# A change to a kernel

A Trainium2 kernel in raw Bass. Each change is traced through the code before it is run; then its result is given, and at the end why.

## The inputs

From the reference program:

~~~python
kernel_name = 'mk_xattn_ffn_d2_seqx_r4_5405a5'
~~~

The reference program's inputs, by name, type and shape:

~~~text
x: float32 [16, 100, 512]
ctx_512: float32 [16, 361, 128]
L0_xattn_Wq: float32 [2048, 512]
L0_xattn_w_kc_q: float32 [16, 128, 384]
L0_xattn_w_kc_kv: float32 [16, 128, 128]
L0_xattn_W_qr: float32 [16, 384, 64]
L0_xattn_W_kr: float32 [16, 128, 64]
L0_xattn_Wo: float32 [512, 2048]
L0_ffn_w_gate_up: float32 [4096, 512]
L0_ffn_w_proj: float32 [512, 2048]
L1_xattn_Wq: float32 [512, 512]
L1_xattn_Wkv_expand: float32 [1024, 128]
L1_xattn_Wout: float32 [512, 512]
L1_ffn_gate_weight: float32 [32, 512]
L1_ffn_gate_up_proj: float32 [32, 384, 512]
L1_ffn_down_proj: float32 [32, 512, 192]
L1_ffn_layer_alpha: float32 []
~~~

## The kernel

This version passes the check below. Parts that the changes do not touch are left out, as marked.

~~~python
from contextlib import ExitStack
import numpy as np
import concourse.bass as bass
from concourse import mybir
ALU = mybir.AluOpType
ACT = mybir.ActivationFunctionType
AX = mybir.AxisListType.X
F32 = mybir.dt.float32
F16 = mybir.dt.float16
BF16 = mybir.dt.bfloat16
P = 128
BATCH, SEQ, DIM = 16, 100, 512
TOK = BATCH * SEQ
KT = DIM // P
CB = 4
CH = CB * SEQ
NCH = BATCH // CB
KEYS, DC = 361, 128
KEYT = [128, 128, KEYS - 256]
HEADS, HK, DCQ, RD = 16, 128, 384, 64
GROUPS = HEADS // 4
ROWS = HEADS * SEQ
FIRST_TILE = (0, 4, 7, 10, -(-ROWS // P))
HID = 4 * DIM
HT = HID // P
QG = 64
HD = DIM // HEADS
NEXP, INTER, TOPK, TAU = 32, 192, 8, 0.05
PAIRS = NEXP // 2
LN_EPS = 1e-5
RMS_EPS = float(np.finfo(np.float32).eps)
MASKED = -1e30
class Steps:
    def __init__(self, core, name, per=1, depth=0):
        self.sem, self.per, self.depth = core.sem(name), per, depth
    def start(self, engine):
        engine.sem_inc(self.sem, self.per * self.depth)
    def after(self, n, part=None):
        return n * self.per + self.depth * self.per + (self.per if part is None else part)
    def room(self, n):
        return n * self.per + self.per
class Slots:
    def __init__(self, core, name, slots, per, depth=0):
        self.of = [Steps(core, f"{name}{p}", per, depth) for p in range(slots)]
    def start(self, engine):
        for s in self.of:
            s.start(engine)
    def __getitem__(self, p):
        return self.of[p]
class Core:
    def __init__(self, nc, whole):
        self.nc, self.whole = nc, whole
        self.sems, self.early = whole, []
    def sem(self, name):
        handle = self.sems.enter_context(self.nc.semaphore(name))
        if self.sems is not self.whole:
            self.early.append(handle)
        return handle
    def first_stage(self):
        self.sems = self.first = ExitStack()
    def others(self):
        self.sems = self.whole
    def clear_first(self, sp):
        for handle in self.early:
            sp.sem_clear(handle)
# ... lines 66 to 71 stand in the diff
    nc, made = core.nc, core.made
    n = [0]
    def alone(ins):
        n[0] += 1
        ins.then_inc(made, 1)
        pool.wait_ge(made, n[0])
    def identity():
        alone(nc.gpsimd.memset(core.ident[:, :], 0.0))
        alone(nc.gpsimd.affine_select(out=core.ident[:, :], in_=core.ident[:, :], compare_op=ALU.not_equal,
                                      fill=1.0, base=0, pattern=[[-1, P]], channel_multiplier=1))
        assert n[0] == IDENT_MADE
    def columns(first, last):
        for e in range(first, last):
            alone(nc.gpsimd.memset(core.descend[:, e:e + 1], float(NEXP - e)))
    def others():
        alone(nc.gpsimd.memset(core.unseen[:, :, :], 0.0))
        alone(nc.gpsimd.memset(core.ones[:, :], 1.0))
        alone(nc.gpsimd.memset(core.gsum[:, :], 0.0))
        alone(nc.gpsimd.affine_select(out=core.unseen[:, :, :], in_=core.unseen[:, :, :], compare_op=ALU.is_ge,
                                      fill=1.0, base=0, pattern=[[0, 4], [-1, SEQ]], channel_multiplier=1))
        alone(nc.gpsimd.tensor_scalar(core.causal[:, :, :], core.unseen[:, :, :], MASKED, None, ALU.mult))
        for g in range(P // QG):
            alone(nc.gpsimd.memset(core.gsum[g * QG:(g + 1) * QG, g * QG:(g + 1) * QG], 1.0))
        alone(nc.gpsimd.tensor_copy(core.ident_b[:, :], core.ident[:, :]))
    return identity, columns, others
IDENT_MADE = 2
C_SCALE, KR_SCALE, N_SCALE = 256.0, 16.0, 16.0
QR_DOWN = 16.0
QP_DOWN = C_SCALE / QR_DOWN * KR_SCALE
class LayerNorm:
    def __init__(self, core, ctx, tag, group, banks=2):
        self.core, self.group, self.tag = core, group, tag
        self.stat, self.small = Steps(core, f"{tag}_stats", per=group), Steps(core, f"{tag}_small", per=12)
        self.rooted, self.normed = Steps(core, f"{tag}_rooted"), Steps(core, f"{tag}_normed")
        self.turned, self.hi = Steps(core, f"{tag}_turned", depth=2), Steps(core, f"{tag}_hi")
        self.lo = Steps(core, f"{tag}_lo", depth=max(banks, 1))
        self.st = core.sb(ctx, f"{tag}_st", [SEQ, group, 6], F32)
        self.t = core.sb(ctx, f"{tag}_t", [SEQ, 10, group], F32)
        if banks:
            self.take_buffers(ctx, banks)
    def take_buffers(self, ctx, banks):
        self.nb, self.lo.depth = banks, banks
        self.h = self.core.sb(ctx, f"{self.tag}_h", [SEQ, 2, DIM], F32)
        self.ps = self.core.banks(ctx, f"{self.tag}_ps", banks)
    def regroup(self, group):
        self.group = self.stat.per = group
    def moments(self, dve, b, j):
        row = self.core.x_rows[:, bass.ds(b, 1), :].rearrange("p b f -> p (b f)")
        self.core.nc.vector.bn_stats(self.st[:, bass.ds(j, 1), :].rearrange("p j f -> p (j f)"), row
                                     ).then_inc(self.stat.sem, 1)
    def cols(self, ap, b):
        return ap[:, :, bass.ds(b * SEQ, SEQ)]
    def sums(self, p):
        return self.ps[p % self.nb][:, 0:KT * SEQ].rearrange("p (k s) -> p k s", k=KT)
    def statistics(self, dve, g, taken=False):
        if not taken:
            for j in range(self.group):
                self.moments(dve, g * self.group + j, j)
        self.before_root(dve, g)
        self.after_root(dve, g)
    def counted(self, dve, g, steps):
        def done(ins):
            steps[0] += 1
            ins.then_inc(self.small.sem, 1)
            dve.wait_ge(self.small.sem, self.small.after(g, steps[0]))
        return done
    def before_root(self, dve, g):
        nc, st = self.core.nc, self.st[:, 0:self.group, :]
        mean_sum, diff, m2, mean, d2, var = (self.t[:, k, 0:self.group] for k in range(6))
        done = self.counted(dve, g, [0])
        dve.wait_ge(self.stat.sem, self.stat.after(g))
        done(nc.vector.tensor_tensor(mean_sum, st[:, :, 1], st[:, :, 4], ALU.add))
        done(nc.vector.tensor_tensor(diff, st[:, :, 1], st[:, :, 4], ALU.subtract))
        done(nc.vector.tensor_tensor(m2, st[:, :, 2], st[:, :, 5], ALU.add))
        done(nc.vector.tensor_scalar(mean, mean_sum, 0.5, None, ALU.mult))
        done(nc.vector.tensor_tensor(d2, diff, diff, ALU.mult))
        done(nc.vector.scalar_tensor_tensor(var, d2, DIM / 4.0, m2, ALU.mult, ALU.add))
        done(nc.vector.tensor_scalar(var, var, 1.0 / DIM, LN_EPS, ALU.mult, ALU.add))
    def after_root(self, dve, g):
        nc = self.core.nc
# ... lines 152 to 162 left out
    def norm(self, dve, b, p, j, use=None, t=None):
# ... lines 164 to 176 left out
    def high(self, act, b, p, use=None):
        act.wait_ge(self.turned.sem, self.turned.after(b if use is None else use))
        self.core.nc.scalar.activation(self.cols(self.core.hT_hi, b), self.sums(p), ACT.Copy).then_inc(self.hi.sem, 1)
    def low(self, dve, b, p, use=None):
# ... lines 181 to 193 left out
def prepare(core, w):
    nc = core.nc
    core.gate = (w["gateT"], w["alpha"])
# ... lines 197 to 211 left out
    with ExitStack() as ctx:
# ... lines 213 to 237 left out
        with nc.Block() as block:
            @block.sync
            def _(sp):
# ... lines 241 to 280 left out
            def _(pool):
# ... lines 282 to 306 left out
            def _(pe):
# ... lines 308 to 349 left out
            def _(act):
# ... lines 351 to 393 left out
            def _(dve):
# ... lines 395 to 454 left out
        self.nc, self.core, D = core.nc, core, self.D
# ... lines 456 to 510 left out
def attention0(core, w_ternary, ln_next):
# ... lines 512 to 531 left out
    with ExitStack() as ctx:
        kvp = core.sb(ctx, "kvp", [P, 2, 4, 3, DC], F16)
        qr = core.sb(ctx, "qr", [P, 2, 2, CH], F16)
# ... lines 535 to 538 left out
        oT = core.sb(ctx, "oT", [P, 2, CH], F32)
# ... lines 540 to 544 left out
        sbank = ctx.enter_context(nc.psum_tensor("s_banks", [P, 4, 512], F32))
# ... lines 546 to 548 left out
        def q_bank(c, hp):
            return sbank[:, 0, 0:CH] if c else tb[hp % 2][:, 0:CH]
# ... lines 551 to 555 left out
        def sums_at(u):
            return tb[1][:, :] if u % 2 else sbank[:, 1, :]
# ... lines 558 to 566 left out
        def banks_of(k):
            return sbank[:, k:k + 2, 0:CH].rearrange("p e (b s) -> p e b s", b=CB)
        def place_of(c, u):
            return c * KT + u // D, u % D
        with nc.Block() as block:
            @block.sync
            def _(sp):
# ... lines 574 to 597 left out
            def _(pe):
                def queries(c, hp):
# ... lines 600 to 609 left out
                    for j, (w, a, k) in enumerate(terms):
                        last = nc.tensor.matmul(q_bank(c, hp), w[:, k, m], a[:, k, c * CH:(c + 1) * CH],
                                                start=(j == 0), stop=(j == len(terms) - 1))
                    last.then_inc(qr_sum.sem, 1)
                def against_keys(c, hp):
# ... lines 615 to 623 left out
                    for j, (w, part) in enumerate(terms):
                        for e in range(2):
                            r = slice(e * RD, (e + 1) * RD)
                            last = nc.tensor.matmul(sbank[:, k_banks(c, hp) + e, 0:CH], w[r, hp, :],
                                                    qr[r, hp % 2, part, :], start=(j == 0), stop=(j == 2))
                    last.then_inc(qp_sum.sem, 1)
                def scores(c, s, e):
# ... lines 631 to 639 left out
                    for i, n in halves(s, e):
                        at = (FIRST_TILE[g] + i) * P
                        for j, (a, k) in enumerate(((0, 2), (1, 2), (0, 3))):
                            last = nc.tensor.matmul(
                                sbank[0:n, i, 0:KEYS], qp[:, a, bi, at:at + n],
# ... lines 645 to 678 left out
                def output(c, i, first=0, last=HALF):
# ... lines 680 to 687 left out
                    for j in range(first, last):
# ... lines 689 to 694 left out
                        op = nc.tensor.matmul(ob[m % 2][:, 0:CH], w[:, h, f], cT[:, a, :, h * SEQ:(h + 1) * SEQ],
# ... lines 696 to 766 left out
            def _(act):
# ... lines 768 to 777 left out
                def exps(c, s, e):
# ... lines 779 to 784 left out
                    for i, n in tiles:
                        nc.scalar.activation(pr[0:n, s % 3, i, :], sbank[0:n, i, 0:KEYS], ACT.Exp,
# ... lines 787 to 799 left out
                def copy_out(c, m):
                    act.wait_ge(o_sum.sem, o_sum.after(c * KT + m))
                    nc.scalar.activation(oT[:, m % 2, :], ob[m % 2][:, 0:CH], ACT.Copy).then_inc(o_copied.sem, 1)
# ... lines 803 to 853 left out
            def _(pool):
# ... lines 855 to 863 left out
            def _(dve):
# ... lines 865 to 878 left out
                def peaks(c, s, e):
# ... lines 880 to 882 left out
                    nc.vector.tensor_reduce(small[0:n, s % 3, 0, first:last], sbank[0:n, first:last, 0:KEYS],
# ... lines 884 to 970 left out
class ExpertSplit:
    D = 4
    def __init__(self, core, ctx):
        self.core, self.nc, D = core, core.nc, self.D
# ... lines 975 to 1012 left out
    def lo(self, dve, c, j):
        dve.wait_ge(self.hi_done.sem, self.hi_done.after(c * SPLITS + j))
        for (f, o), (_, hi) in zip(self.areas(j, 1), self.areas(j, 0)):
# ... lines 1016 to 1024 left out
def norm_and_load(core, ln):
    core.first_norm = ln
    core.up_parts = [core.up_in] + [core.sem(f"up_weights_in{g}") for g in range(1, HT // 4)]
    with ExitStack() as ctx:
        ln.take_buffers(ctx, 2)
        with core.nc.Block() as block:
            @block.sync
            def _(sp):
# ... lines 1033 to 1039 left out
            def _(dve):
# ... lines 1041 to 1044 left out
            def _(pe):
# ... lines 1046 to 1049 left out
            def _(act):
# ... lines 1051 to 1058 left out
def ffn0(core, t):
# ... lines 1060 to 1069 left out
    core.split_gu = nc.dram_tensor("split_gu", [PAIRS, P, KT, 2 * 2 * 2 * INTER], F16, kind="Internal").ap()
    core.split_d = nc.dram_tensor("split_d", [PAIRS, P, 2, 3 * DIM], F16, kind="Internal").ap()
    with ExitStack() as ctx:
        es = ExpertSplit(core, ctx)
        sg = core.sb(ctx, "sg", [P, 2, CH], F32)
        hf = core.sb(ctx, "hf", [P, 2, CH], F32)
        sq = core.sb(ctx, "sq", [P, 3, CH], F32)
        tot = sq[:, 2, :]
        hh = core.sb(ctx, "hid", [P, 2, HT, CH], F16)
        dT = core.sb(ctx, "dT", [P, 2, CH], F32)
# ... lines 1080 to 1092 left out
        with nc.Block() as block:
            @block.sync
            def _(sp):
# ... lines 1096 to 1117 left out
            def _(pe):
                def up(c, t):
# ... lines 1120 to 1125 left out
                    for ps, mt in ((g_ps[t % 2], t), (u_ps[t % 2], HT + t)):
                        for k in range(KT):
                            for a in (core.hT_hi, core.hT_lo):
                                last = nc.tensor.matmul(ps[:, 0:CH], weights(mt, k), a[:, k, bass.ds(c * CH, CH)],
# ... lines 1130 to 1139 left out
                def down(c, m):
                    pe.wait_ge(core.down_in, 16)
                    pe.wait_ge(d_copied.sem, d_copied.room(c * KT + m))
                    for k in range(HT):
                        if m == 0 and (k == 0 or k >= HT - 4):
                            pe.wait_ge(lo.sem, lo.after(c * HT + (k or HT - 5)))
                        for a in range(2):
                            last = nc.tensor.matmul(d_ps[m % 2][:, 0:CH],
# ... lines 1148 to 1182 left out
            def _(act):
# ... lines 1184 to 1186 left out
                def gate(c, t):
# ... lines 1188 to 1190 left out
                    nc.scalar.activation(sg[:, t % 2, :], g_ps[t % 2][:, 0:CH], ACT.Silu).then_inc(gated.sem, 1)
# ... lines 1192 to 1202 left out
                def chunk(c, before):
# ... lines 1204 to 1219 left out
                    for m in range(KT):
                        act.wait_ge(d_sum.sem, d_sum.after(c * KT + m))
                        nc.scalar.activation(dT[:, m % 2, :], d_ps[m % 2][:, 0:CH], ACT.Copy).then_inc(d_copied.sem, 1)
# ... lines 1223 to 1232 left out
            def _(dve):
# ... lines 1234 to 1239 left out
                def product(c, t):
# ... lines 1241 to 1245 left out
                    nc.vector.scalar_tensor_tensor(hf[:, t % 2, :], sg[:, t % 2, :], H_SCALE, u_ps[t % 2][:, 0:CH],
# ... lines 1247 to 1353 left out
HQ = HEADS // KT
OWN = HQ - 1
LAG = 2
LAST = BATCH + LAG + 4
NORM2_FROM = 2
# ... lines 1359 to 1365 left out
def outs_at(s):
    return [pair_at(s, LAG, BATCH + LAG - 1)] if pair_at(s, LAG, BATCH + LAG - 1) else []
def norms_at(s):
    return [pair_at(s, LAG + 2, BATCH + LAG + 1)] if pair_at(s, LAG + 2, BATCH + LAG + 1) else []
def sums_at(s):
    return [c for c in range(NCH) if s == (BATCH, BATCH, BATCH + 2, BATCH + LAG + 3)[c]]
def bank_uses():
    order = [("qk", 0, j) for j in range(QK)] + [("v", 0)]
    for s in range(LAST):
        b, c, i = s - LAG, s // CB + 1, s % CB
        old = 0 <= b < BATCH
        if old:
            order += [("turn", b, j) for j in range(HQ)]
# ... lines 1379 to 1382 left out
        if old:
# ... lines 1384 to 1386 left out
        if 0 <= s - NORM2_FROM < CB:
            order += [("ln2", BATCH - CB + s - NORM2_FROM)]
        for k, m in outs_at(s):
            order += [("out", k, m), ("out", k, m + 1), ("rows", k, m), ("rows", k, m + 1)]
        for k, j in norms_at(s):
            order += [("ln", k * CB + j), ("ln", k * CB + j + 1)]
    return order
def attention1(core, ln_all):
# ... lines 1395 to 1397 left out
    core.mask = core.hT_lo[0:SEQ, 0, 0:BATCH * NEXP].rearrange("p (b e) -> p b e", e=NEXP)
# ... lines 1399 to 1401 left out
    scored, peak, scaled = Steps(core, "scored1"), Steps(core, "peak1"), Steps(core, "peak1_scaled")
    powered, shifted = Steps(core, "exp1", per=KT * OWN + 1), Steps(core, "shifted1")
    totalled, inverse, weighed = Steps(core, "totals1"), Steps(core, "inverse1"), Steps(core, "weighed1")
    turned, p_hi = Steps(core, "turned1", per=HQ), Steps(core, "p1_hi", per=HQ)
# ... lines 1406 to 1413 left out
    core.xtab = nc.dram_tensor("xtab", [TOK, XCOLS], F32, kind="Internal").ap()
    core.acc = [nc.dram_tensor(f"acc{k}", [TOK, DIM], F32, kind="Internal").ap() for k in range(NACC)]
# ... lines 1416 to 1422 left out
    with ExitStack() as ctx:
# ... lines 1424 to 1426 left out
        qT = core.sb(ctx, "qT", [P, 2, 2, KT, CH], F16)
        kT = core.sb(ctx, "kT", [P, 2, 2, KT, CH], F16)
# ... lines 1429 to 1432 left out
        aT = core.sb(ctx, "aT", [P, 2, 2, KT, CH], F16)
        oT = core.sb(ctx, "oT1", [P, 2, CH], F32)
# ... lines 1435 to 1439 left out
        def spare(k, at, *shape):
            n = 2 * int(np.prod(shape))
            ap = core.hT_lo[0:SEQ, k, at:at + n].bitcast(F32)
            return ap.rearrange("p (b e) -> p b e", e=shape[1]) if len(shape) == 2 else ap
# ... lines 1444 to 1446 left out
        core.gate_parts = pg, comb, t8, kept8, over_total, factor
# ... lines 1448 to 1457 left out
        sbank = ctx.enter_context(nc.psum_tensor("s1_banks", [P, HQ, 512], F32))
# ... lines 1459 to 1467 left out
        def group(ap, j):
            return ap.rearrange("p (m j) k -> p j m k", j=HQ)[:, j]
        def own(ap):
            return ap.rearrange("p (m j) k -> p j m k", j=HQ)[:, OWN:HQ]
        def own_of(row):
            return row.rearrange("p (m j) -> p j m", j=HQ)[:, OWN:HQ]
        with nc.Block() as block:
            @block.sync
            def _(sp):
# ... lines 1477 to 1484 left out
                for k in range(NCH):
                    for m in range(KT):
                        sp.wait_ge(tb.sem(("rows", k, m)), tb.after(("rows", k, m)))
                    sp.dma_start(core.acc[0][k * CH:(k + 1) * CH, :].rearrange("(b s) d -> s b d", s=SEQ),
# ... lines 1489 to 1498 left out
            def _(pe):
# ... lines 1500 to 1507 left out
                def project_qk(c, j):
# ... lines 1509 to 1512 left out
                    m, s = slice((j % KT) * P, (j % KT + 1) * P), slice(c * CH, (c + 1) * CH)
# ... lines 1514 to 1518 left out
                    sum_up(bank[:, 0:CH], terms).then_inc(j_sum.sem, 1)
                def project_v(b):
                    bank = take(("v", b))
                    s = slice(b * SEQ, (b + 1) * SEQ)
                    terms = [(lat[:, a, s], wkv[:, w, 1, :]) for w, a in ((0, 0), (0, 1), (1, 0))]
                    sum_up(bank[0:SEQ, :], terms).then_inc(j_sum.sem, 1)
                def scores(b):
                    c, s = b // CB, slice(b % CB * SEQ, (b % CB + 1) * SEQ)
                    if b % CB == 0:
                        for j in (KT - 1, QK - 1):
                            pe.wait_ge(tb.sem(("qk", c, j)), tb.after(("qk", c, j)))
                    for j in range(HQ):
                        if b and j < OWN:
                            pe.wait_ge(powered.sem, powered.after(b - 1, KT * (j + 1)))
                        elif b:
                            pe.wait_ge(shifted.sem, shifted.after(b - 1))
                        nc.tensor.matmul(sbank[0:SEQ, j, 0:CH], core.ident_b[0:SEQ, 0:SEQ],
                                         core.causal[:, :, :].rearrange("p h k -> p (h k)"),
                                         start=True, stop=False, skip_group_check=True)
                    for m in range(KT):
                        for i, (a, k) in enumerate(((0, 0), (1, 0), (0, 1))):
                            for j in range(HQ):
                                r = slice(32 * j, 32 * j + 32)
                                last = nc.tensor.matmul(sbank[0:SEQ, j, m * SEQ:(m + 1) * SEQ], qT[r, c % 2, a, m, s],
                                                        kT[r, c % 2, k, m, s], start=False, stop=(i == 2),
                                                        skip_group_check=True)
                    last.then_inc(scored.sem, 1)
                def turn(b, j):
                    if j == 0:
                        pe.wait_ge(weighed.sem, weighed.after(b))
                    bank = take(("turn", b, j))
                    for m in range(KT):
                        last = nc.tensor.transpose(bank[0:SEQ, m * SEQ:(m + 1) * SEQ], pr[:, b % 3, HQ * m + j, :],
                                                   core.ident[0:SEQ, 0:SEQ])
                    last.then_inc(turned.sem, 1)
                def values(b):
                    pb = take(("values", b))
                    pe.wait_ge(tb.sem(("v", b)), tb.after(("v", b)))
                    for j in range(HQ):
                        pe.wait_ge(tb.sem(("turn", b, j)), tb.after(("turn", b, j)))
                    for m in range(KT):
                        for i, (w, a) in enumerate(((0, 0), (0, 1), (1, 0))):
                            for j in range(HQ):
                                n = HQ * m + j
                                last = nc.tensor.matmul(pb[32 * j:32 * j + 32, m * SEQ:(m + 1) * SEQ],
                                                        v[:, b % 4, w, n * HD:(n + 1) * HD], pT[:, a, n, :],
                                                        start=(i == 0), stop=(i == 2), skip_group_check=True)
                    last.then_inc(pv.sem, 1)
                def output(k, m):
                    pe.wait_ge(tb.sem(("values", k * CB + CB - 1)), tb.after(("values", k * CB + CB - 1)))
                    bank = take(("out", k, m))
                    terms = [(wo[:, w, n, m * P:(m + 1) * P], aT[:, k % 2, a, n, :]) for n in range(KT)
                             for w, a in ((0, 0), (0, 1), (1, 0))]
                    sum_up(bank[:, 0:CH], terms).then_inc(o_sum.sem, 1)
                def output_rows(k, m):
                    pe.wait_ge(tb.sem(("out", k, m)), tb.after(("out", k, m)))
                    bank = take(("rows", k, m))
                    for bi in range(CB):
                        last = nc.tensor.transpose(bank[0:SEQ, bi * P:(bi + 1) * P],
                                                   oT[:, m % 2, bi * SEQ:(bi + 1) * SEQ], core.ident[:, :])
                    last.then_inc(o_turned.sem, 1)
                def norm_turn(b):
                    pe.wait_ge(ln.normed.sem, ln.normed.after(b))
                    bank = take(("ln", b))
                    for k in range(KT):
                        last = nc.tensor.transpose(bank[:, k * SEQ:(k + 1) * SEQ], h[:, b % HB, k * P:(k + 1) * P],
                                                   core.ident[0:SEQ, 0:SEQ])
                    last.then_inc(ln.turned.sem, 1)
                def norm2_turn(b):
                    pe.wait_ge(ln2.normed.sem, ln2.normed.after(b - (BATCH - CB)))
                    bank = take(("ln2", b))
                    for k in range(KT):
                        last = nc.tensor.transpose(bank[:, k * SEQ:(k + 1) * SEQ], h[:, b % 2, k * P:(k + 1) * P],
                                                   core.ident[0:SEQ, 0:SEQ])
                    last.then_inc(ln2.turned.sem, 1)
                def logit_sums(c):
                    pe.wait_ge(powered.sem, powered.after(BATCH - 1, KT))
                    for b in range(c * CB, (c + 1) * CB):
                        pe.wait_ge(tb.sem(("ln", b)), tb.after(("ln", b)))
                        s = slice(b * SEQ, (b + 1) * SEQ)
                        terms = [(a[:, k, s], gw[:, w, k, :]) for k in range(KT) for a, w in
                                 ((core.hT_hi, 0), (core.hT_lo, 0), (core.hT_hi, 1))]
# ... lines 1601 to 1606 stand in the diff
                    pe.wait_ge(w_lo, min(j, KT) + 1)
                    project_qk(0, j)
                project_v(0)
                for s in range(LAST):
                    b, c, i = s - LAG, s // CB + 1, s % CB
                    old = 0 <= b < BATCH
                    if s < BATCH:
                        scores(s)
                    if old:
                        for j in range(HQ):
                            turn(b, j)
                    if s == BATCH:
# ... lines 1619 to 1624 stand in the diff
                        project_qk(c, i)
                    if old:
# ... lines 1627 to 1632 stand in the diff
                        pe.wait_ge(w_lo, KT + 2)
                        output(k, m)
                        output(k, m + 1)
                        output_rows(k, m)
                        output_rows(k, m + 1)
                    for k, j in norms_at(s):
                        norm_turn(k * CB + j)
                        norm_turn(k * CB + j + 1)
                    if s > BATCH:
                        for k in sums_at(s):
                            logit_sums(k)
            @block.scalar
            def _(act):
                act.wait_ge(w_in, 64)
                for m in range(KT):
                    n = slice(m * P, (m + 1) * P)
                    nc.scalar.activation(wq[:, 0, :, n], w_f[:, 0:KT, n], ACT.Copy, scale=W1_Q).then_inc(w_hi, 1)
                for out, a, b, scale in ((wkv, 2 * KT, 2 * KT + 2, W1_KV), (wo, KT, 2 * KT, W1_O)):
                    nc.scalar.activation(out[:, 0], w_f[:, a:b, :], ACT.Copy, scale=scale).then_inc(w_hi, 1)
                act.wait_ge(g_in, 32)
                nc.scalar.activation(gw[:, 0], gf[:, :, :], ACT.Copy, scale=W2).then_inc(g_hi, 1)
                def qk_high(c, j):
                    act.wait_ge(j_sum.sem, j_sum.after(job_qk(c, j)))
                    nc.scalar.activation(qk_parts(c, j, 0), tb.bank(("qk", c, j))[:, 0:CH], ACT.Copy, scale=qk_scale(j)
                                         ).then_inc(j_hi.sem, 1)
                def v_high(b):
                    act.wait_ge(j_sum.sem, j_sum.after(job_v(b)))
                    nc.scalar.activation(v[:, b % 4, 0, :], tb.bank(("v", b))[0:SEQ, :], ACT.Copy, scale=K_UP / W1_KV
                                         ).then_inc(j_hi.sem, 1)
                def exps(b, j):
                    if j == 0:
                        act.wait_ge(scaled.sem, scaled.after(b))
                    if j == OWN:
                        act.wait_ge(shifted.sem, shifted.after(b))
                        e = own(pr[:, b % 3])
                        nc.scalar.activation(e, e, ACT.Exp, scale=SCORE_SCALE).then_inc(powered.sem, 1)
                        return
                    for m in range(KT):
                        n = HQ * m + j
                        nc.scalar.activation(pr[:, b % 3, n, :], sbank[0:SEQ, j, m * SEQ:(m + 1) * SEQ], ACT.Exp,
                                             bias=sm[:, b % 3, 1, n:n + 1], scale=SCORE_SCALE,
                                             accum_out=sm[:, b % 3, 2, n:n + 1]).then_inc(powered.sem, 1)
                def probs_high(b, j):
                    act.wait_ge(turned.sem, turned.after(b, j + 1))
                    nc.scalar.activation(group(pT[:, 0], j),
                                         tb.bank(("turn", b, j))[0:SEQ, 0:CH].rearrange("p (m k) -> p m k", m=KT),
                                         ACT.Copy).then_inc(p_hi.sem, 1)
                def attended_high(b):
                    act.wait_ge(pv.sem, pv.after(b))
                    c, s = b // CB, slice(b % CB * SEQ, (b % CB + 1) * SEQ)
                    nc.scalar.activation(aT[:, c % 2, 0, :, s],
                                         tb.bank(("values", b))[:, 0:CH].rearrange("p (m s) -> p m s", m=KT), ACT.Copy
                                         ).then_inc(a_hi.sem, 1)
                def copy_out(k, m):
                    act.wait_ge(o_sum.sem, o_sum.after(k * KT + m))
                    if k * KT + m >= 2:
                        act.wait_ge(o_turned.sem, o_turned.after(k * KT + m - 2))
                    nc.scalar.activation(oT[:, m % 2, :], tb.bank(("out", k, m))[:, 0:CH], ACT.Copy
                                         ).then_inc(tb.sem(("out", k, m)), 1)
                def row_high(b):
                    act.wait_ge(ln.normed.sem, ln.normed.after(b))
                    if b >= 2:
                        act.wait_ge(row_saved[b % 2].sem, row_saved[b % 2].after(b // 2 - 1))
                    nc.scalar.activation(row[:, b % 2, 0, :], h[:, b % HB, :], ACT.Copy).then_inc(row_hi.sem, 1)
                def norm_high(b):
                    act.wait_ge(ln.turned.sem, ln.turned.after(b))
                    nc.scalar.activation(core.hT_hi[:, :, b * SEQ:(b + 1) * SEQ],
                                         tb.bank(("ln", b))[:, 0:KT * SEQ].rearrange("p (k s) -> p k s", k=KT), ACT.Copy
                                         ).then_inc(ln.hi.sem, 1)
                def norm2_high(b):
                    act.wait_ge(ln2.turned.sem, ln2.turned.after(b - (BATCH - CB)))
                    nc.scalar.activation(core.hT_hi[:, :, b * SEQ:(b + 1) * SEQ],
                                         tb.bank(("ln2", b))[:, 0:KT * SEQ].rearrange("p (k s) -> p k s", k=KT),
                                         ACT.Copy).then_inc(ln2.hi.sem, 1)
                ln2.root(act, 0)
                for j in range(QK):
                    qk_high(0, j)
                v_high(0)
                for s in range(LAST):
                    b, c, i = s - LAG, s // CB + 1, s % CB
                    old = 0 <= b < BATCH
                    if old:
                        for j in range(HQ):
# ... lines 1716 to 1723 left out
                    if old:
# ... lines 1725 to 1727 left out
                    if 0 <= s - NORM2_FROM < CB:
                        norm2_high(BATCH - CB + s - NORM2_FROM)
                    for k, m in outs_at(s):
# ... lines 1731 to 1734 left out
                    for k, j in norms_at(s):
# ... lines 1736 to 1748 left out
            def _(pool):
# ... lines 1750 to 1759 left out
                for s in range(LAST):
                    if s < BATCH:
                        normalise(s)
                    for k, j in norms_at(s):
# ... lines 1764 to 1766 left out
            def _(dve):
# ... lines 1768 to 1783 left out
                def qk_low(c, j):
                    use = ("qk", c, j)
                    dve.wait_ge(j_hi.sem, j_hi.after(job_qk(c, j)))
                    nc.vector.scalar_tensor_tensor(qk_parts(c, j, 1), tb.bank(use)[:, 0:CH], qk_scale(j),
# ... lines 1788 to 1793 left out
                def peaks(b):
# ... lines 1795 to 1797 left out
                    s = sbank[0:SEQ, :, 0:CH].rearrange("p j (m k) -> p m j k", m=KT)
# ... lines 1799 to 1803 left out
                def shift(b):
                    top = own_of(sm[:, b % 3, 0, :])
                    nc.vector.tensor_tensor(own(pr[:, b % 3]),
                                            sbank[0:SEQ, OWN:HQ, 0:CH].rearrange("p j (m k) -> p j m k", m=KT),
                                            top.unsqueeze(3).to_broadcast([SEQ, HQ - OWN, KT, SEQ]), ALU.add
# ... lines 1809 to 1815 left out
                def probs_low(b, j):
                    use = ("turn", b, j)
                    dve.wait_ge(p_hi.sem, p_hi.after(b, j + 1))
                    nc.vector.tensor_tensor(group(pT[:, 1], j),
                                            tb.bank(use)[0:SEQ, 0:CH].rearrange("p (m k) -> p m k", m=KT),
                                            group(pT[:, 0], j), ALU.subtract).then_inc(tb.sem(use), 1)
                def attended_low(b):
# ... lines 1823 to 1825 left out
                    nc.vector.tensor_tensor(aT[:, c % 2, 1, :, s],
                                            tb.bank(use)[:, 0:CH].rearrange("p (m s) -> p m s", m=KT),
# ... lines 1828 to 1868 left out
                def choose():
                    lg = sbank[0:SEQ, 0, 0:BATCH * NEXP].rearrange("p (b e) -> p b e", e=NEXP)
# ... lines 1871 to 1899 left out
                for s in range(LAST):
                    b, c, i = s - LAG, s // CB + 1, s % CB
                    old = 0 <= b < BATCH
                    if s < BATCH:
                        peaks(s)
                    if old:
                        for j in range(HQ):
# ... lines 1907 to 1909 left out
                    if 0 <= s - NORM2_FROM < CB:
                        norm2_row(s - NORM2_FROM)
                    for k, j in norms_at(s):
# ... lines 1913 to 1926 left out
                    if old:
# ... lines 1928 to 1930 left out
                    if 0 <= s - NORM2_FROM < CB:
                        norm2_low(BATCH - CB + s - NORM2_FROM)
                    for k, m in outs_at(s):
# ... lines 1934 to 1941 left out
                    for k, j in norms_at(s):
# ... lines 1943 to 1958 left out
        self.core, self.nc = core, core.nc
# ... lines 1960 to 1962 left out
        core, q, x, r = self.core, e // 2, e % 2, e % NB * RING
# ... lines 1964 to 1975 left out
def route(core, t, ew, ln):
# ... lines 1977 to 1995 left out
    core.sources = core.sb(core.whole, "slot_sources", [P, TABLE], mybir.dt.int32)
    core.xg = core.sb(core.whole, "xg", [P, NX, XCOLS], F32)
    core.tile_tab = core.sb(core.whole, "tile_tab", [1, TABLE // GROUP, 3, GROUP], mybir.dt.int32)
    core.end_tab = core.sb(core.whole, "end_tab", [1, NEXP], mybir.dt.int32)
    core.put_tab = core.sb(core.whole, "put_tab", [1, NO], mybir.dt.int32)
    core.ident_h = core.sb(core.whole, "ident_h", [P, P], F16)
    with ExitStack() as ctx:
# ... lines 2003 to 2017 left out
        after = core.sb(ctx, "tile_after", [NEXP, TILES], BF16)
# ... lines 2019 to 2039 left out
        with nc.Block() as block:
            @block.sync
            def _(sp):
# ... lines 2043 to 2048 left out
            def _(pe):
# ... lines 2050 to 2053 left out
                nc.tensor.matmul(rank, core.unseen[:, 0, :], mask[:, :, :], start=True, stop=False,
                                 skip_group_check=True)
# ... lines 2056 to 2059 left out
                for b in range(BATCH - 1):
                    later = BATCH - 1 - b
                    last = nc.tensor.matmul(rank[:, b + 1:BATCH, :], ones[0:SEQ, 0:SEQ],
                                            mask[:, b:b + 1, :].to_broadcast([SEQ, later, NEXP]),
                                            start=False, stop=(b == BATCH - 2), skip_group_check=True)
# ... lines 2065 to 2076 left out
            def _(act):
# ... lines 2078 to 2094 left out
            def _(pool):
# ... lines 2096 to 2100 left out
                const(nc.gpsimd.tensor_copy(tri[:, 0, :], core.unseen[0:NEXP, 0, 0:NEXP]))
                pool.wait_ge(consts, n[0])
                const(nc.gpsimd.tensor_tensor(tri[:, 1, :], tri[:, 0, :], core.ident_b[0:NEXP, 0:NEXP], ALU.add))
# ... lines 2104 to 2125 left out
            def _(dve):
# ... lines 2127 to 2218 left out
def experts(core, t, ew, out):
# ... lines 2220 to 2231 left out
    with ExitStack() as ctx:
# ... lines 2233 to 2251 left out
        with nc.Block() as block:
            @block.sync
            def _(sp):
# ... lines 2255 to 2276 left out
            def _(pool):
# ... lines 2278 to 2301 left out
            def _(pe):
# ... lines 2303 to 2315 left out
                def load_place(i):
                    _, regs = nc.values_load_multi_w_load_instructions(
# ... lines 2318 to 2375 left out
            def _(act):
# ... lines 2377 to 2393 left out
                def weigh(i):
                    if i % GROUP == 0:
                        _, regs = nc.values_load_multi_w_load_instructions(
# ... lines 2397 to 2416 left out
            def _(dve):
# ... lines 2418 to 2451 left out
def build(nc, t, out):
    with ExitStack() as whole:
        core = Core(nc, whole)
        core.kv_parts = nc.dram_tensor("kv_parts", [BATCH, P, 4 * 3 * DC], F16, kind="Internal").ap()
        core.lat_parts = nc.dram_tensor("lat_parts", [P, 2, TOK], F16, kind="Internal").ap()
        core.ternary = nc.dram_tensor("ternary", [P, UNITS, DIM], BF16, kind="Internal").ap()
        core.combine = nc.dram_tensor("combine", [NEXP, TOK], F32, kind="Internal").ap()
        core.x_rows = core.sb(whole, "x_rows", [SEQ, BATCH, DIM], F32)
        core.hT_hi = core.sb(whole, "hT_hi", [P, KT, TOK], F16)
        core.hT_lo = core.sb(whole, "hT_lo", [P, KT, TOK], F16)
        core.ident = core.sb(whole, "ident", [P, P], F32)
        core.ident_b = core.sb(whole, "ident_b", [P, P], BF16)
        core.gsum = core.sb(whole, "gsum", [P, P], BF16)
        core.unseen = core.sb(whole, "unseen", [SEQ, 4, SEQ], BF16)
        core.causal = core.sb(whole, "causal", [SEQ, 4, SEQ], BF16)
        core.ones = core.sb(whole, "ones", [P, 1], F32)
        core.made = core.sem("const_made")
        core.descend = core.sb(whole, "descend", [SEQ, NEXP], F32)
# ... lines 2470 to 2489 left out
        core.accT = core.sb(whole, "accT", [P, KT, TOK], F32)
# ... lines 2491 to 2494 left out
def laid_out(i):
    f = {k: np.asarray(v) for k, v in i.items()}
    def by_partition(v):
        n, rows, m = v.shape
# ... lines 2499 to 2520 left out
def kernel(**inputs):
# ... lines 2522 to 2525 left out
    t = {k: nc.dram_tensor(f"in_{k}", v.shape, mybir.dt.from_np(v.dtype), kind="ExternalInput").ap()
# ... lines 2527 to 2531 left out
~~~

## The check

Each version is built for the chip and then run in the instruction-level simulator with its race detector on. The run must end, and the outputs must be finite and agree with the reference within bounds. A version can fail by a data race, a semaphore race, a deadlock, NaN or inf, wrong values, a read of memory that it has not written, or a refusal by the build. The simulator fills memory that was never written with NaN and refuses most reads of bytes that still belong to an earlier tile. The race detector takes semaphore waits and drains, with what follows from them, as order. Queue order serves between TensorE's matmuls and transposes, except in the row-tile case below; on another engine it does not order a compute instruction's write after an earlier compute instruction's read, whatever the distance. It also counts as data races, when nothing orders them, two engines on one PSUM bank and 32-partition quadrant, reads included; two matmuls from different row tiles of one tiling mode into one bank and quadrant; and two Pool instructions in which different Q7 cores both read or both write the same 16 partitions, the cores being counted from each operand's start partition. A wait on an engine's compute instruction covers its earlier compute instructions. Most reads of SBUF or PSUM bytes last written under another tensor's name are refused, padding included.

## Change 1, to the kernel above

~~~diff
--- before.py
+++ after.py
@@ -66,6 +66,11 @@
         self.first.close()
     def sb(self, ctx, name, shape, dt):
         return ctx.enter_context(self.nc.sbuf_tensor(name, shape, dt))
+    def keep_warm(self, out, times):
+        n = out.shape[-1] // SEQ
+        for _ in range(times):
+            self.nc.tensor.matmul(out, self.ident_b[0:SEQ, :], self.unseen[:, 0:n, :].rearrange("p h k -> p (h k)"),
+                                  start=True, stop=True, skip_group_check=True)
     def banks(self, ctx, name, n, dt=F32):
         return [ctx.enter_context(self.nc.psum_tensor(f"{name}{i}", [P, 512], dt)) for i in range(n)]
 def constants(core, pool):
@@ -1601,6 +1606,7 @@
                         last = sum_up(sbank[0:SEQ, 0, b * NEXP:(b + 1) * NEXP], terms)
                     if c == NCH - 1:
                         last.then_inc(logits, 1)
+                idle = sbank[:, HQ - 1, CH:CH + SEQ]
                 ln.start_pe(pe)
                 ln2.start_pe(pe)
                 for j in range(QK):
@@ -1619,6 +1625,8 @@
                         pe.wait_ge(g_lo, 1)
                         for k in sums_at(s):
                             logit_sums(k)
+                    if old and s + 1 < BATCH:
+                        core.keep_warm(idle, 14)
                     if s + 1 < BATCH:
                         project_v(s + 1)
                     if c < NCH:
@@ -1627,6 +1635,8 @@
                         values(b)
                     if c < NCH:
                         project_qk(c, KT + i)
+                    if s < BATCH and (0 <= s - NORM2_FROM < CB or outs_at(s) or norms_at(s)):
+                        core.keep_warm(idle, 8)
                     if 0 <= s - NORM2_FROM < CB:
                         norm2_turn(BATCH - CB + s - NORM2_FROM)
                     for k, m in outs_at(s):
~~~

### Trace

1. The hunks in order.
 - Hunk 1 adds `keep_warm(out, times)`: `times` matmuls with stationary `ident_b[0:SEQ, :]`, moving `unseen[:, 0:n, :]`, `start=True, stop=True`, no increment and no wait.
 - Hunk 2 names `idle = sbank[:, HQ - 1, CH:CH + SEQ]`.
 - Hunk 3 issues 14 such matmuls after the turns, when `old and s + 1 < BATCH`.
 - Hunk 4 issues 8 after `project_qk(c, KT + i)`, when `s < BATCH` and a norm2, out or norm job follows.

2. Shapes. HQ = 16 // 4 = 4, so `idle` is index 3 of `s1_banks` `[P, 4, 512]` fp32. Each index is 2048 bytes, one PSUM bank. CH = 400, so the columns are 400..499, below 512. `n` = 100 // 100 = 1. Stationary is 100 x 128 bf16, moving 100 x 100 bf16, output 128 x 100 fp32. The contraction and output sizes agree, and TensorE may write PSUM. This closes as legal.

3. Who writes the operands? `constants` on Pool writes `unseen` and `ident_b` in `others()`. `scores` already reads `ident_b` and `causal`, and `causal` is computed from `unseen` in the same counted chain, with `ident_b` copied last. A consumer that has `ident_b` therefore has `unseen`. `route` still reads it as `core.unseen`, so the name holds.

4. Does `start=True` damage an open accumulation in bank 3? The Trainium skill says such a matmul clears the written bits over the whole bank in the quadrants it writes, not the data. `scores(s)` opens its groups with the causal matmul and closes them at `stop=(i == 2)`, before `keep_warm` is issued. Matmuls complete in program order. The next `scores(s + 1)` opens bank 3 with `start=True` again. `logit_sums` uses `sbank[0:SEQ, 0, ...]`, bank 0. Columns 400..499 lie outside the score columns 0..399, so values survive in that respect.

5. Who else touches bank 3? On DVE, `peaks(b)` forms `s = sbank[0:SEQ, :, 0:CH]`, all four banks, and `shift(b)` reads `sbank[0:SEQ, OWN:HQ, 0:CH]`, with OWN = 3: exactly bank 3. These cover partitions 0..99, quadrants 0 to 3. `idle` covers partitions 0..127, so all those quadrants are shared. The columns differ, but the skill's PSUM page states that different addresses in one bank and quadrant still collide, and that it should be guarded by bank × quadrant. ACT's `exps` reads banks with j < OWN; its OWN branch works on `pr`.

6. Does a wait put the 14 matmuls after those reads? Take s = 2, the first trip with `old` (b = 0). PE runs `scores(2)`: for j = 3 it waits `shifted.after(1)`, which covers the previous batch's bank-3 read only. It then fills the banks and increments `scored`. That increment is what lets DVE begin `peaks(2)`, then later `shift(2)`.
 PE goes on with `turn(0, 0..3)`. It waits `weighed.after(0)`, the softmax weights of batch 0, whose chain does not depend on `peaks(2)`. Each turn also does `take(...)`. Then the 14 matmuls enter bank 3. None waits for `peak` or `shifted` of batch 2.

7. Could `take` order it anyway? Its body is left out, as is the number of transposing banks. PSUM has eight banks and `s1_banks` holds four, so up to four remain. With four used in turn, `turn(0, 0..3)` takes banks whose former users stand in step 1 of `bank_uses()`; their releases come from DVE work queued before `peaks(2)`. These give nothing about `peaks(2)`. The releases issued after `peaks(2)`, `probs_low(0, j)`, are first awaited explicitly in `values(0)`, after hunk 3. The four-bank count is an inference from the PSUM size.

8. Middle and last trips. At s = 9, b = 7: `scores(9)` waits `shifted` of 8, the turns wait `weighed` of 7, and the 14 matmuls run against `peaks(9)` and `shift(9)`. At s = 14 the same holds; at s = 15 hunk 3 is off. The old code needed `shifted.after(b - 1)` before PE re-entered bank 3; the new writes come one batch earlier than that wait.

9. Hunk 4. `values(b)` waits for `("turn", b, j)`, which DVE raises in `probs_low`, queued after `peaks(s)`. So `peaks` is probably covered. Where `shift(s)` stands in the DVE loop is left out, so this place stays open. It does not alter the finding.

10. Weighing. There is no cycle, since no wait was added; no uninitialised read; no space growth; scores finite on an ordered schedule. The fault met first is hunk 3 at s = 2: PE writes bank 3 while DVE's `peaks(2)` or `shift(2)` reads the same bank and quadrants with nothing ordering them. The forecast is a PSUM bank race.

Verdict before the run: it fails with a data race (chance of passing: 5 in 100).

### Result

The version failed with a data race.

~~~text
PsumBankConflict: PSUM bank conflict (core 0): PE WRITE(s1_banks) and the earlier DVE READ(s1_banks) both use PSUM bank 3, partitions 0-31, and nothing orders them: the earlier instruction is DVE instruction #1802 and engine PE is only synchronized with DVE instructions through #1801.
Prior Instruction I-18039 : DVE TensorReduce wait:S[scored1]>=3 out=[dt.float32@sm1_set+128:[[192, 100], [1, 16]]] in=[dt.float32@s1_banks_set:[[2048, 100], [100, 4], [512, 4], [1, 100]]] op=AluOpType.max axis=AxisListType.X negate=True  update:S[peak1]++1
Current Instruction I-14130 :  PE Matmult out=[dt.float32@s1_banks_set+1936:[[2048, 128], [1, 100]]] in=[dt.bfloat16@unseen_set:[[400, 100], [1, 100]], dt.bfloat16@ident_b_set:[[128, 100], [1, 128]]] start_tensor_calc=True stop_tensor_calc=True tile_size=(128, 128) tile_position=(0, 0) 
~~~

## Why change 1 failed

Another version passed the same check. Against the failing version:

~~~diff
--- before.py
+++ after.py
@@ -71,6 +71,9 @@
         for _ in range(times):
             self.nc.tensor.matmul(out, self.ident_b[0:SEQ, :], self.unseen[:, 0:n, :].rearrange("p h k -> p (h k)"),
                                   start=True, stop=True, skip_group_check=True)
+    def load_only(self, times):
+        for _ in range(times):
+            self.nc.tensor.ldweights(self.ident_b[:, :])
     def banks(self, ctx, name, n, dt=F32):
         return [ctx.enter_context(self.nc.psum_tensor(f"{name}{i}", [P, 512], dt)) for i in range(n)]
 def constants(core, pool):
@@ -1606,7 +1609,6 @@
                         last = sum_up(sbank[0:SEQ, 0, b * NEXP:(b + 1) * NEXP], terms)
                     if c == NCH - 1:
                         last.then_inc(logits, 1)
-                idle = sbank[:, HQ - 1, CH:CH + SEQ]
                 ln.start_pe(pe)
                 ln2.start_pe(pe)
                 for j in range(QK):
@@ -1626,7 +1628,7 @@
                         for k in sums_at(s):
                             logit_sums(k)
                     if old and s + 1 < BATCH:
-                        core.keep_warm(idle, 14)
+                        core.load_only(16)
                     if s + 1 < BATCH:
                         project_v(s + 1)
                     if c < NCH:
@@ -1636,7 +1638,7 @@
                     if c < NCH:
                         project_qk(c, KT + i)
                     if s < BATCH and (0 <= s - NORM2_FROM < CB or outs_at(s) or norms_at(s)):
-                        core.keep_warm(idle, 8)
+                        core.load_only(10)
                     if 0 <= s - NORM2_FROM < CB:
                         norm2_turn(BATCH - CB + s - NORM2_FROM)
                     for k, m in outs_at(s):
~~~

The message pairs PE's `Matmult` into `s1_banks` at offset 1936 with DVE's `TensorReduce`, op max, waiting `S[scored1]>=3`, so batch 2. 1936 = 3 * 512 + 400: `idle = sbank[:, HQ - 1, CH:CH + SEQ]`, bank 3. The reduce reads `s = sbank[0:SEQ, :, 0:CH]`, all four banks.

`scores(2)` ends with `last.then_inc(scored.sem, 1)`, which frees that reduce to start. PE meanwhile goes through `turn(0, j)`, whose printed wait is `weighed.after(0)`, and then issues `core.keep_warm(idle, 14)`. Nothing there waits for `peak` or `shifted` of batch 2; the message has PE synchronized with DVE only through #1801, and the reduce is #1802. The columns are disjoint, but the rule, in the check's text and on the Trainium skill's PSUM page, goes by bank and 32-partition quadrant.

In the passing kernel the next write to bank 3 is in `scores(b)`, behind `shifted.after(b - 1)`.

The repair deletes `idle` and replaces both calls by `load_only`, whose `ldweights` writes no PSUM. That cures it. A chip is exposed too: the skill says the hardware does not arbitrate, raises `PSUM_COLLISION`, and colliding readers mostly get wrong data. Whether the two overlap in time on a chip is not run.

The trace in hindsight. The forecast was right. Step 6 decided it: at s = 2 no wait for `peak` or `shifted` of batch 2 stands before the 14 matmuls; step 5 supplied the bank and quadrant overlap. The message gives the same batch, bank and reader, naming the reduce in `peaks`, where step 10 left "`peaks(2)` or `shift(2)`" open. Step 7 rested on a guess of four remaining banks because `take` is left out; the message's limit at #1801 settles that doubt. Step 9's "probably covered" rested on left-out DVE lines, and the result does not settle hunk 4, since the run stopped earlier; the passing version has no PSUM write there. One small slip stands in step 7: step 1 of the PE loop issues only three banked jobs, `project_v(2)`, `project_qk(1, 1)` and `project_qk(1, KT + 1)`, so with four banks in turn one former user stands in step 0; the conclusion is unchanged.

To carry over. When filler matmuls are aimed at unused columns of a PSUM bank, find every other engine's access to that bank and quadrant, read or write, and what orders the filler against it; disjoint columns give no protection.
